# A change to a kernel

A Trainium2 kernel in raw Bass. Each change is traced through the code before it is run; then its result is given, and at the end why.

## The inputs

The reference program's inputs, by name, type and shape:

~~~text
L0_attn_x: float32 [16, 512, 128]
L0_attn_Wq: float32 [128, 128]
L0_attn_Wk: float32 [128, 128]
L0_attn_Wv: float32 [128, 128]
L0_attn_Wproj: float32 [128, 128]
L0_attn_lambda_q1: float32 [4]
L0_attn_lambda_k1: float32 [4]
L0_attn_lambda_q2: float32 [4]
L0_attn_lambda_k2: float32 [4]
L0_ffn_ln1_w: float32 [128]
L0_ffn_ln2_w: float32 [128]
L0_ffn_Wq: float32 [128, 128]
L0_ffn_Wk: float32 [128, 32]
L0_ffn_Wv: float32 [128, 32]
L0_ffn_Wo: float32 [128, 128]
L0_ffn_Wr: float32 [128, 8]
L0_ffn_Wg: float32 [8, 128, 256]
L0_ffn_Wu: float32 [8, 128, 256]
L0_ffn_Wd: float32 [8, 256, 128]
L1_attn_Wq: float32 [8, 128, 128]
L1_attn_bq: float32 [8, 128]
L1_attn_Wk: float32 [8, 128, 128]
L1_attn_bk: float32 [8, 128]
L1_attn_Wv: float32 [8, 128, 128]
L1_attn_bv: float32 [8, 128]
L1_attn_Wo: float32 [8, 128, 128]
L1_attn_bo: float32 [8, 128]
L1_attn_ln1_s: float32 [8, 128]
L1_attn_ln1_b: float32 [8, 128]
L1_attn_W1: float32 [8, 128, 512]
L1_attn_b1: float32 [8, 512]
L1_attn_W2: float32 [8, 512, 128]
L1_attn_b2: float32 [8, 128]
L1_attn_ln2_s: float32 [8, 128]
L1_attn_ln2_b: float32 [8, 128]
L1_ffn_fast_b: float32 [16, 16]
L1_ffn_w_fc: float32 [512, 128]
L1_ffn_w_proj: float32 [128, 512]
L1_ffn_u: float32 [512, 16]
L1_ffn_v: float32 [16, 128]
L1_ffn_gate: float32 []
~~~

## The kernel

This version passes the check below. Parts that the changes do not touch are left out, as marked.

~~~python
from contextlib import ExitStack
import concourse.bass as bass
from concourse import mybir
F32 = mybir.dt.float32
BF16 = mybir.dt.bfloat16
ALU = mybir.AluOpType
ACT = mybir.ActivationFunctionType
AX = mybir.AxisListType
P = 128
SEQ = 512
NT = SEQ // P
HD = 8
NH = 16
SLOT = 64
SPLIT = 6
BIG = -1.0e30
SCALE = float(HD) ** -0.5
LN_EPS = 1e-5
OFF_DIAG = {0: (512, 384), 2: (896, 128), 1: (1024, 256)}
HEAD_COLS = 1280
def ds(start, size):
    return bass.ds(start, size)
def tile_of(T, b, t):
    return T[:, ds(NT * b + t, 1), :].rearrange("p a d -> p (a d)")
def grouped_attention(nc, C, XT, H, NB):
    VD = 8
    KV = 4
    KR = 6 * HD
    RING = 5
    BUF = 3
# ... lines 31 to 37 stand in the diff
            return ctx.enter_context(nc.sbuf_tensor("ga_" + name, shape, dt))
        def sem(name):
            own.append(nc.alloc_semaphore(name="ga_" + name))
            return own[-1]
        wq = sb("wq", [P, 2, P])
        wk = sb("wk", [P, 2 * KV * HD])
        wv = sb("wv", [P, KV * HD])
        wout = sb("wout", [P, P])
        lnw = sb("lnw", [P, 1])
        rope = sb("rope", [P, 2, SEQ])
        k_rope = sb("k_rope", [2 * KV * HD, SEQ])
        pair_sum = sb("pair_sum", [2 * KV * HD, KV * HD])
        stats = sb("stats", [P, NT, 6])
        mv = sb("mv", [P, NT, 2])
        rstd = sb("rstd", [P, 4, NT])
        xn = sb("xn", [P, NT, P])
        xnT = sb("xnT", [P, SEQ])
        rotA = sb("rotA", [P, SEQ])
        rotB = sb("rotB", [P, SEQ])
        rotK = sb("rotK", [2 * KV * HD, SEQ])
        restK = sb("restK", [KV * HD, SEQ])
        partsQ = sb("partsQ", [P, 3, SEQ], BF16)
        partsK = sb("partsK", [KV * HD, 3, SEQ], BF16)
        qT = sb("qT", [P, BUF, 8, SEQ], BF16)
        kT = sb("kT", [P, BUF, KV, SEQ], BF16)
        V = sb("V", [P, BUF, NT, KV, 32])
        PT = sb("PT", [P, RING, 2, HEAD_COLS])
        bm = sb("bm", [P, NH, 9])
        mx = sb("mx", [P, NT, NH])
        mp = sb("mp", [P, NT, 2, 3, 8], BF16)
        mT = sb("mT", [48, SEQ], BF16)
        oT = sb("oT", [P, SEQ])
        rsum = sb("rsum", [P, 4 * NT])
        y = sb("y", [P, NT, P])
        yT = sb("yT", [P, SEQ])
# ... lines 73 to 80 stand in the diff
        w_loaded = sem("w_loaded")
        w_scaled = sem("w_scaled")
        ones_ready = sem("ones_ready")
        zeroed = sem("zeroed")
        stats_ready = sem("stats_ready")
        xn_ready = sem("xn_ready")
        h_ready = sem("h_ready")
        xT_filled = sem("xT_filled")
        xT_copied = sem("xT_copied")
        q_filled = sem("q_filled")
        qs_filled = sem("qs_filled")
        kk_filled = sem("kk_filled")
        k_summed = sem("k_summed")
        v_filled = sem("v_filled")
        v_taken = sem("v_taken")
        cos_done = sem("cos_done")
        sin_done = sem("sin_done")
        kk_done = sem("kk_done")
        k_taken = sem("k_taken")
        rotated = sem("rotated")
        q_two = sem("q_two")
        k_two = sem("k_two")
        q_split = sem("q_split")
        k_split = sem("k_split")
        q_stored = sem("q_stored")
        k_stored = sem("k_stored")
        m_stored = sem("m_stored")
        q_loaded = sem("q_loaded")
        k_loaded = sem("k_loaded")
        m_loaded = sem("m_loaded")
        max_filled = sem("max_filled")
        max_taken = sem("max_taken")
        shift_ready = sem("shift_ready")
        m_turned = sem("m_turned")
        mT_copied = sem("mT_copied")
        scored = sem("scored")
        probs = sem("probs")
        av_ready = sem("av_ready")
        o_copied = sem("o_copied")
        o_turned = sem("o_turned")
        o_used = sem("o_used")
        y_ready = sem("y_ready")
        yT_filled = sem("yT_filled")
        yT_copied = sem("yT_copied")
        proj_filled = sem("proj_filled")
        sum_done = sem("sum_done")
# ... lines 127 to 132 stand in the diff
                if taken[0] is not None:
                    pe.wait_ge(*taken[0])
            def turn_x(c):
                bank_free()
                pe.wait_ge(xn_ready, c + 1)
                for t in range(NT):
                    last = pe.transpose(M[:, t * P:(t + 1) * P], xn[:, t, :], C["ident"][:, :])
                last.then_inc(xT_filled, 1)
                taken[0] = (xT_copied, c + 1)
            def project_q(c):
                bank_free()
                pe.matmul(M[:, :], wq[:, 0, :], xnT[:, :], start=True, stop=True
                          ).then_inc(q_filled, 1)
                taken[0] = (cos_done, c + 1)
            def project_qs(c):
                bank_free()
                pe.matmul(M[:, :], wq[:, 1, :], xnT[:, :], start=True, stop=True
                          ).then_inc(qs_filled, 1)
                taken[0] = (sin_done, c + 1)
            def project_kk(c):
                bank_free()
                pe.matmul(M[0:2 * KV * HD, :], wk[:, :], xnT[:, :], start=True, stop=True
                          ).then_inc(kk_filled, 1)
                taken[0] = (kk_done, c + 1)
            def sum_k(c):
                bank_free()
                pe.matmul(M[0:KV * HD, :], pair_sum[:, :], rotK[:, :], start=True, stop=True
                          ).then_inc(k_summed, 1)
                taken[0] = (k_taken, c + 1)
            def project_v(c):
                bank_free()
                for t in range(NT):
                    last = pe.matmul(M[:, t * 32:(t + 1) * 32], xnT[:, t * P:(t + 1) * P], wv[:, :],
                                     start=(t == 0), stop=(t == NT - 1), skip_group_check=True)
                last.then_inc(v_filled, 1)
                taken[0] = (v_taken, c + 1)
            def turn_max(c):
                bank_free()
                pe.wait_ge(shift_ready, c + 1)
                for t in range(NT):
                    last = pe.transpose(Mb[0:48, t * P:(t + 1) * P],
                                        mp[:, t, :, :, :].rearrange("p i j h -> p (i j h)"),
                                        C["identb"][:, :])
                last.then_inc(m_turned, 1)
                taken[0] = (mT_copied, c + 1)
            def turn_o(b, g):
                bank_free()
                pe.wait_ge(o_copied, 4 * b + g + 1)
                for t in range(NT):
                    last = pe.transpose(M[:, t * P:(t + 1) * P], oT[:, t * P:(t + 1) * P],
                                        C["ident"][:, :])
                last.then_inc(o_turned, 1)
                taken[0] = (o_used, 4 * b + g + 1)
            def turn_y(p):
                bank_free()
                pe.wait_ge(y_ready, p + 1)
                for t in range(NT):
                    last = pe.transpose(M[:, t * P:(t + 1) * P], y[:, t, :],
                                        C["ident"][:, :])
                last.then_inc(yT_filled, 1)
                taken[0] = (yT_copied, p + 1)
            def project_out(p):
                bank_free()
                for t in range(NT):
                    last = pe.matmul(M[:, t * P:(t + 1) * P], yT[:, t * P:(t + 1) * P], wout[:, :],
                                     start=(t == 0), stop=(t == NT - 1), skip_group_check=True)
                last.then_inc(proj_filled, 1)
                taken[0] = (sum_done, p + 1)
            def operands(n, i, rows):
                pair, buf = n % 8, (n // 8) % BUF
                r = slice(64 * i, 64 * i + rows)
                return qT[r, buf, pair, :], kT[r, buf, pair // 2, :]
            def score(n, part):
# ... lines 206 to 221 stand in the diff
                            o, cols = LATER[j]
                            o, q0 = o - 512 * part, SEQ - cols
                        last = pe.matmul(bank[:, o:o + cols], k[:, j * P:(j + 1) * P],
                                         q[:, q0:q0 + cols], start=(part > 0),
                                         stop=(part > 0 or j == 3), skip_group_check=True)
                last.then_inc(scored, 1)
            def max_scores(n, part):
                u = 3 * n + part
# ... lines 230 to 247 stand in the diff
            def weigh(n, rounds):
                for r in rounds:
                    j, off = r // 2, r % 2
                    for c in range(4):
                        o, cols = LATER[j] if off else (j * P, P)
                        q0 = SEQ - cols if off else j * P
                        last = pe.matmul(O[32 * c:32 * c + 32, q0:q0 + cols],
                                         V[:, (n // 4) % BUF, j, n % 4, :],
                                         PT[:, (2 * n + c // 2) % RING, c % 2, o:o + cols],
                                         start=(r == 1), stop=(r == 6), skip_group_check=True)
                return last
            pe.wait_ge(w_scaled, 1)
            pe.wait_ge(zeroed, 1)
            for b in range(-3, NB + 1):
# ... lines 262 to 268 stand in the diff
                    if attending:
# ... lines 270 to 276 stand in the diff
                    if s == 5 and exists(p):
                        project_out(p)
                    if s == 6 and exists(c3):
                        project_q(c3)
                    if s == 7 and exists(c3):
                        project_qs(c3)
                    if scanning:
                        max_scores(m, 0)
                    if weighing and s % 2 == 0:
                        pe.wait_ge(probs, 6 * group + 6)
                        if group:
                            pe.wait_ge(o_copied, group)
                        weigh(group, EARLY[0])
                    if weighing and s % 2 == 1:
                        weigh(group, DIAG[0])
                    if attending:
                        score(n, 1)
                    if scanning:
                        max_scores(m, 1)
                    if s == 0 and exists(p):
                        turn_o(p, 2)
                    if s == 2 and exists(p):
                        turn_o(p, 3)
                    if s == 3 and exists(c):
                        turn_max(c)
                    if s == 4 and exists(b):
                        turn_o(b, 0)
                    if s == 5 and exists(c3):
                        turn_x(c3)
                    if s == 6 and exists(b):
                        turn_o(b, 1)
                    if s == 7 and exists(c3):
                        project_kk(c3)
                    if attending:
                        score(n, 2)
                    if scanning:
                        max_scores(m, 2)
                    if weighing and s % 2 == 0:
                        weigh(group, EARLY[1])
                    if weighing and s % 2 == 1:
                        weigh(group, DIAG[1]).then_inc(av_ready, 1)
        def act_program(act):
            def copy_xT(c):
                act.wait_ge(xT_filled, c + 1)
                if c:
                    act.wait_ge(v_filled, c)
                act.activation(xnT[:, :], M[:, :], ACT.Copy).then_inc(xT_copied, 1)
            def copy_v(c):
                act.wait_ge(v_filled, c + 1)
                if c >= BUF:
                    act.wait_ge(av_ready, 4 * (c - BUF + 1))
                act.activation(V[:, c % BUF, :, :, 0:VD].rearrange("p t h d -> p (t h) d"),
                               M[:, 0:P].rearrange("p (a d) -> p a d", d=VD), ACT.Copy
                               ).then_inc(v_taken, 1)
            def copy_max(c):
                act.wait_ge(m_turned, c + 1)
                if c:
                    act.wait_ge(m_stored, 16 * c)
                act.activation(mT[:, :], Mb[0:48, 0:SEQ], ACT.Copy).then_inc(mT_copied, 1)
            def copy_o(b, g):
                n = 4 * b + g
                act.wait_ge(av_ready, n + 1)
                if n:
                    act.wait_ge(o_turned, n)
                act.activation(oT[:, :], O[:, :], ACT.Copy).then_inc(o_copied, 1)
            def copy_yT(p):
                act.wait_ge(yT_filled, p + 1)
                act.activation(yT[:, :], M[:, :], ACT.Copy).then_inc(yT_copied, 1)
            def exponentials(n, part):
                u = 3 * n + part
                act.wait_ge(scored, u + 1)
                if part == 0 and n >= RING:
# ... lines 349 to 355 stand in the diff
            for b in range(-3, NB + 1):
                p, c, c2, c3 = b - 1, b + 1, b + 2, b + 3
                for s in range(8):
                    n = 8 * b + s + 1
                    attending = 0 <= n < 8 * NB
                    if s == 0 and exists(p):
                        copy_o(p, 2)
                    if s == 2 and exists(p):
                        copy_o(p, 3)
                    if s == 4 and exists(b):
                        copy_o(b, 0)
                    if s == 6 and exists(b):
# ... lines 368 to 374 stand in the diff
                    if attending:
                        exponentials(n, 1)
                    if s == 3 and exists(c):
                        copy_max(c)
                    if s == 5 and exists(c3):
                        copy_xT(c3)
                    if attending:
                        exponentials(n, 2)
        def pool_program(pool):
            def scales(c):
                pool.wait_ge(stats_ready, c + 1)
                pool.tensor_tensor(rstd[:, 0, :], mv[:, :, 1], C["ln_eps"][:, :], ALU.add)
                pool.drain()
                pool.tensor_tensor(rstd[:, 0, :], rstd[:, 0, :], C["half"][:, 0:NT], ALU.pow)
                pool.drain()
                pool.tensor_tensor(rstd[:, 1, :], mv[:, :, 1], rstd[:, 0, :], ALU.mult)
                pool.drain()
                pool.tensor_tensor(rstd[:, 1, :], rstd[:, 1, :], rstd[:, 0, :], ALU.mult)
                pool.drain()
                pool.tensor_tensor(rstd[:, 1, :], rstd[:, 1, :], C["ln_eps"][:, :], ALU.add)
                pool.drain()
                pool.tensor_tensor(rstd[:, 1, :], rstd[:, 1, :], C["half"][:, 0:NT], ALU.pow)
                pool.drain()
                pool.tensor_tensor(rstd[:, 2, :], rstd[:, 1, :], rstd[:, 0, :], ALU.mult)
                pool.drain()
            def normalise(c):
                if c:
                    pool.wait_ge(xT_filled, c)
                for t in range(NT):
                    last = pool.tensor_scalar(xn[:, t, :], tile_of(XT, c, t), mv[:, t, 0:1],
                                              rstd[:, 2, t:t + 1], ALU.subtract, ALU.mult)
                last.then_inc(xn_ready, 1)
            def residual(c):
                for t in range(NT):
                    last = pool.tensor_scalar(tile_of(H, c, t), tile_of(XT, c, t), mv[:, t, 0:1],
                                              rstd[:, 0, t:t + 1], ALU.subtract, ALU.mult)
                last.then_inc(h_ready, 1)
            def rotate(c):
                pool.wait_ge(sin_done, c + 1)
                pool.tensor_tensor(rotA[:, :], rotA[:, :], rotB[:, :], ALU.add).then_inc(rotated, 1)
            def third_q(c):
                pool.wait_ge(q_two, c + 1)
                pool.tensor_tensor(partsQ[:, 2, :], rotB[:, :], partsQ[:, 1, :], ALU.subtract
                                   ).then_inc(q_split, 1)
            def third_k(c):
                pool.wait_ge(k_two, c + 1)
                pool.tensor_tensor(partsK[:, 2, :], restK[:, :], partsK[:, 1, :], ALU.subtract
                                   ).then_inc(k_split, 1)
            def clip(p):
                pool.wait_ge(sum_done, p + 1)
                h = H[:, 4 * p:4 * p + 4, :]
                pool.tensor_scalar(h, h, 100.0, -100.0, ALU.min, ALU.max).then_inc(clipped, 1)
            pool.memset(kT[32:64, :, :, :], 1.0)
            pool.drain()
            pool.memset(kT[96:128, :, :, :], 1.0).then_inc(ones_ready, 1)
            pool.drain()
            for b in range(-3, NB + 1):
                p, c2, c3 = b - 1, b + 2, b + 3
                for s in range(8):
                    if s == 0 and exists(c2):
                        rotate(c2)
                    if s == 0 and exists(c2):
                        third_k(c2)
                    if s == 1 and exists(c2):
                        third_q(c2)
                    if s == 3 and exists(c3):
                        scales(c3)
                        normalise(c3)
                    if s == 5 and exists(c3):
                        residual(c3)
                    if s == 6 and exists(p):
                        clip(p)
            pool.wait_ge(clipped, NB)
        def dve_program(v):
            def measure(c):
                if c:
                    v.wait_ge(h_ready, c)
                for t in range(NT):
                    v.bn_stats(stats[:, t, :], tile_of(XT, c, t))
                v.drain()
                for t in range(NT):
                    last = v.bn_aggr(mv[:, t, :], stats[:, t, :])
                last.then_inc(stats_ready, 1)
            def cosines(c):
                v.wait_ge(q_filled, c + 1)
                v.tensor_tensor(rotA[:, :], M[:, :], rope[:, 0, :], ALU.mult).then_inc(cos_done, 1)
            def sines(c):
                v.wait_ge(qs_filled, c + 1)
                if c:
                    v.wait_ge(q_split, c)
                v.tensor_tensor(rotB[:, :], M[:, :], rope[:, 1, :], ALU.mult).then_inc(sin_done, 1)
            def rotate_k(c):
                v.wait_ge(kk_filled, c + 1)
                v.tensor_tensor(rotK[:, :], M[0:2 * KV * HD, :], k_rope[:, :], ALU.mult
                                ).then_inc(kk_done, 1)
            def split_k(c):
                v.wait_ge(k_summed, c + 1)
                if c:
                    v.wait_ge(k_stored, 48 * c)
                v.tensor_copy(partsK[:, 0, :], M[0:KV * HD, :])
                v.drain()
                v.tensor_tensor(restK[:, :], M[0:KV * HD, :], partsK[:, 0, :], ALU.subtract
                                ).then_inc(k_taken, 1)
                v.drain()
                v.tensor_copy(partsK[:, 1, :], restK[:, :]).then_inc(k_two, 1)
            def split_q(c):
                v.wait_ge(rotated, c + 1)
                if c:
                    v.wait_ge(q_stored, 48 * c)
                v.tensor_copy(partsQ[:, 0, :], rotA[:, :])
                v.drain()
                v.tensor_tensor(rotB[:, :], rotA[:, :], partsQ[:, 0, :], ALU.subtract)
                v.drain()
                v.tensor_copy(partsQ[:, 1, :], rotB[:, :]).then_inc(q_two, 1)
            def take_max(n, part):
                u = 3 * n + part
# ... lines 491 to 501 stand in the diff
                v.tensor_tensor(mx[:, 3, :], bm[:, :, 3], bm[:, :, 4], ALU.max)
                v.tensor_scalar(mx[:, 0, :], bm[:, :, 0], -1.0, None, ALU.mult)
                v.scalar_tensor_tensor(out=mx[:, 1, :], in0=bm[:, :, 1], scalar=1.0,
                                       in1=bm[:, :, 7], op0=ALU.mult, op1=ALU.max)
                v.scalar_tensor_tensor(out=mx[:, 2, :], in0=bm[:, :, 2], scalar=1.0,
                                       in1=bm[:, :, 8], op0=ALU.mult, op1=ALU.max)
                v.drain()
                v.tensor_tensor(mx[:, 3, :], mx[:, 3, :], bm[:, :, 5], ALU.max)
                v.drain()
                v.tensor_tensor(mx[:, 3, :], mx[:, 3, :], bm[:, :, 6], ALU.max)
                v.drain()
                v.tensor_scalar(mx[:, 1:4, :], mx[:, 1:4, :], -1.0, None, ALU.mult)
                v.drain()
                if c:
                    v.wait_ge(m_turned, c)
                full = mx[:, :, :].rearrange("p t (h i) -> p t i h", i=2)
                for j in range(3):
                    last = v.tensor_copy(mp[:, :, :, j, :], full)
                    if j < 2:
                        v.drain()
                        v.tensor_tensor(full, full, mp[:, :, :, j, :], ALU.subtract)
                        v.drain()
                last.then_inc(shift_ready, 1)
            def combine(b, g):
                v.wait_ge(o_turned, 4 * b + g + 1)
                o = M[:, :].rearrange("p (a d) -> p a d", d=32)
                v.reciprocal(rsum[:, :], o[:, :, VD])
                v.drain()
                if g == 0 and b:
                    v.wait_ge(yT_filled, b)
                lanes = y[:, :, 4 * VD * g:4 * VD * (g + 1)].rearrange("p t (c d) -> p t c d", d=VD)
                shares = rsum[:, :].rearrange("p (t c) -> p t c", t=NT).unsqueeze(3)
                last = v.tensor_tensor(lanes, o[:, :, 0:VD].rearrange("p (t c) d -> p t c d", t=NT),
                                       shares.to_broadcast([P, NT, 4, VD]), ALU.mult)
                last.then_inc(o_used, 1)
                if g == 3:
                    v.wait_ge(o_used, 4 * b + 4)
                    v.sem_inc(y_ready, 1)
            def add_out(p):
                v.wait_ge(proj_filled, p + 1)
                v.wait_ge(h_ready, p + 1)
                h = H[:, 4 * p:4 * p + 4, :]
                v.tensor_tensor(h, M[:, :].rearrange("p (t d) -> p t d", t=NT), h, ALU.add
                                ).then_inc(sum_done, 1)
            v.memset(V[:, :, :, :, :], 0.0)
            v.drain()
            v.memset(V[:, :, :, :, VD:VD + 1], 1.0).then_inc(zeroed, 1)
            v.wait_ge(w_loaded, 16 * 8)
            v.tensor_scalar(wq[:, :, :], wq[:, :, :], lnw[:, 0:1], None, ALU.mult)
            v.tensor_scalar(wk[:, :], wk[:, :], lnw[:, 0:1], None, ALU.mult)
            v.tensor_scalar(wv[:, :], wv[:, :], lnw[:, 0:1], None, ALU.mult).then_inc(w_scaled, 1)
# ... lines 553 to 559 stand in the diff
                    if s == 0 and exists(c2):
                        split_k(c2)
                    if s == 5 and exists(p):
                        add_out(p)
                    if s == 6 and exists(c3):
                        cosines(c3)
                    if s == 7 and exists(c3):
                        sines(c3)
                    if scanning:
                        take_max(m, 1)
                    if s == 0 and exists(c2):
                        split_q(c2)
                    if scanning:
                        take_max(m, 2)
                    if s == 0 and exists(p):
                        combine(p, 2)
                    if s == 2 and exists(p):
                        combine(p, 3)
                    if s == 2 and exists(c):
                        shift(c)
                    if s == 2 and exists(c3):
                        measure(c3)
                    if s == 4 and exists(b):
                        combine(b, 0)
                    if s == 6 and exists(b):
                        combine(b, 1)
                    if s == 7 and exists(c3):
                        rotate_k(c3)
        def sp_program(sp):
            def store_q(c):
                sp.wait_ge(q_split, c + 1)
                if c >= 2:
                    sp.wait_ge(q_loaded, 32 * (c - 1))
                sp.dma_start(stq[c % 2, :, 0:3, :], partsQ[:, 0:1, :].to_broadcast([P, 3, SEQ])
                             ).then_inc(q_stored, 16)
                sp.dma_start(stq[c % 2, :, 3:5, :], partsQ[:, 1:2, :].to_broadcast([P, 2, SEQ])
                             ).then_inc(q_stored, 16)
                sp.dma_start(stq[c % 2, :, 5:6, :], partsQ[:, 2:3, :]).then_inc(q_stored, 16)
            def store_k(c):
                sp.wait_ge(k_split, c + 1)
                if c >= 2:
                    sp.wait_ge(k_loaded, 32 * (c - 1))
                sp.dma_start(stk[c % 2, :, 0:3, :], partsK[:, 0:3, :]).then_inc(k_stored, 16)
                sp.dma_start(stk[c % 2, :, 3:5, :], partsK[:, 0:2, :]).then_inc(k_stored, 16)
                sp.dma_start(stk[c % 2, :, 5:6, :], partsK[:, 0:1, :]).then_inc(k_stored, 16)
            def load_q(c):
                sp.wait_ge(q_stored, 48 * (c + 1))
                if c >= BUF:
                    sp.wait_ge(scored, 24 * (c - BUF + 1))
                for e in range(2):
                    sp.dma_start(qT[64 * e:64 * e + KR, c % BUF, :, :],
                                 stq[c % 2].rearrange("(p e d) s n -> e (d s) p n", e=2, d=HD)[e]
                                 ).then_inc(q_loaded, 16)
            def load_k(c):
                sp.wait_ge(k_stored, 48 * (c + 1))
                for e in range(2):
                    sp.dma_start(kT[64 * e:64 * e + KR, c % BUF, :, :],
                                 stk[c % 2].rearrange("(g d) s n -> (d s) g n", d=HD)
                                 ).then_inc(k_loaded, 16)
            def store_max(c):
                sp.wait_ge(mT_copied, c + 1)
                if c >= 2:
                    sp.wait_ge(m_loaded, 32 * (c - 1))
                sp.dma_start(stm[c % 2], mT[:, :]).then_inc(m_stored, 16)
            def load_max(c):
                sp.wait_ge(m_stored, 16 * (c + 1))
                for e in range(2):
                    sp.dma_start(qT[64 * e + KR:64 * e + KR + 3, c % BUF, :, :],
                                 stm[c % 2].rearrange("(e j p) n -> e j p n", e=2, j=3)[e]
                                 ).then_inc(m_loaded, 16)
            sp.dma_start(wq[:, :, :], C["g_wq_dram"]).then_inc(w_loaded, 16)
            sp.dma_start(wk[:, :], C["g_wk_dram"]).then_inc(w_loaded, 16)
            sp.dma_start(wv[:, :], C["g_wv_dram"]).then_inc(w_loaded, 16)
            sp.dma_start(lnw[:, :], C["ln1w_dram"]).then_inc(w_loaded, 16)
            sp.dma_start(rope[:, :, :], C["g_rope_dram"]).then_inc(w_loaded, 16)
            sp.dma_start(k_rope[:, :], C["k_rope_dram"]).then_inc(w_loaded, 16)
            sp.dma_start(pair_sum[:, :], C["pair_sum_dram"]).then_inc(w_loaded, 16)
            sp.dma_start(wout[:, :], C["g_wout_dram"]).then_inc(w_loaded, 16)
            sp.wait_ge(ones_ready, 1)
            for b in range(-3, NB):
# ... lines 640 to 656 left out
def diff_attention(nc, C, XT, NB):
# ... lines 658 to 666 left out
    with ExitStack() as ctx:
        def sb(name, shape, dt=F32):
            return ctx.enter_context(nc.sbuf_tensor("da_" + name, shape, dt))
# ... lines 670 to 699 left out
        SX = ctx.enter_context(nc.psum_tensor("da_SX", [P, 2, 512], F32))
        SY = ctx.enter_context(nc.psum_tensor("da_SY", [P, 3, 512], F32))
        O = ctx.enter_context(nc.psum_tensor("da_O", [P, 512], F32))
        M = ctx.enter_context(nc.psum_tensor("da_M", [P, 2, 512], F32))
# ... lines 704 to 746 left out
        def pe_program(pe):
            def turn_x(c):
# ... lines 749 to 751 left out
                elif c == 1:
# ... lines 753 to 765 left out
            def project_qs(c):
                if c >= 2:
                    pe.wait_ge(o_used, 4 * (c - 2) + 2)
                elif c == 1:
# ... lines 770 to 873 left out
            def weigh(n, rounds):
                for r in rounds:
                    j, off = r // 2, r % 2
                    for c in range(4):
                        if off:
                            o, cols = later(c % 2)[j]
                        else:
                            o, cols = j * P, P
                        q0 = SEQ - cols if off else j * P
                        last = pe.matmul(O[32 * c:32 * c + 32, q0:q0 + cols],
                                         V[:, (n // 4) % 2, j, 2 * (n % 4) + c % 2, :],
                                         PT[:, (2 * n + c // 2) % RING, c % 2, o:o + cols],
# ... lines 886 to 954 left out
        def act_program(act):
# ... lines 956 to 965 left out
            def rms(c, x):
# ... lines 967 to 969 left out
                act.activation(rs[:, x, :], M[:, 1, :], ACT.Ln, scale=1.0 / HD,
                               bias=C["rms_eps"][:, 0:1]).then_inc(ss_taken[x], 1)
                act.drain()
                act.activation(rs[:, x, :], rs[:, x, :], ACT.Exp, scale=-0.5).then_inc(rs_ready[x], 1)
# ... lines 974 to 984 left out
            def exp_diagonal(n):
# ... lines 986 to 988 left out
                act.activation(PT[:, n % RING, :, 0:512], SX[:, :, :], ACT.Exp, scale=SCALE
                               ).then_inc(probs_x, 1)
            def exp_later(n):
                act.wait_ge(y_scored, n + 1)
                act.activation(PT[:, n % RING, :, 512:HEAD_COLS],
                               SY[:, :, :].rearrange("p a n -> p (a n)").rearrange(
                                   "p (i n) -> p i n", i=2), ACT.Exp, scale=SCALE
# ... lines 996 to 998 left out
            act.activation(lam_s[:, 2:4], lam_s[:, 0:2], ACT.Exp).then_inc(lam_exps, 1)
# ... lines 1000 to 1075 left out
        def dve_program(v):
# ... lines 1077 to 1157 left out
            v.tensor_reduce(lam_s[:, 0:2], lam[:, 0:4:2, :], AX.X, ALU.add).then_inc(lam_sums, 1)
# ... lines 1159 to 1270 left out
def expert_stage(nc, C, XT, H, NB):
    E, F = 8, 256
    FC = F // P
    with ExitStack() as ctx:
        def sb(name, shape, dt=F32):
            return ctx.enter_context(nc.sbuf_tensor("moe_" + name, shape, dt))
        def ps(name, shape, dt=F32):
            return ctx.enter_context(nc.psum_tensor("moe_" + name, shape, dt))
        def sem(name):
            return C["sems"].enter_context(nc.semaphore("moe_" + name))
# ... lines 1281 to 1321 left out
        def pe_program(pe):
# ... lines 1323 to 1334 left out
            def down(b, e, first):
                pe.wait_ge(a_ready, FC * (E * b + e) + FC)
                if not (first and e < 2):
# ... lines 1338 to 1346 left out
            def step(b, par, first, last_b):
                for e in range(E):
                    for f in range(FC):
                        if not (first and e == 0):
                            pe.wait_ge(a_ready, FC * (E * b + e) + f - 1)
                        elif f == 0:
# ... lines 1353 to 1357 left out
                    if e:
                        down(b, e - 1, first)
# ... lines 1360 to 1364 left out
                down(b, E - 1, first)
# ... lines 1366 to 1369 left out
        def act_program(act):
            def exps(c):
                act.wait_ge(top_ready, c + 1)
                act.activation(ex[:, :, :], ex[:, :, :], ACT.Exp).then_inc(ex_ready, 1)
# ... lines 1374 to 1376 left out
            def step(b, par, first, last_b):
                for e in range(E):
                    for f in range(FC):
                        n = FC * (E * b + e) + f
                        act.wait_ge(gu_filled, n + 1)
                        if not (first and e == 0):
# ... lines 1383 to 1392 left out
        def pool_program(pool):
# ... lines 1394 to 1403 left out
            def step(b, par, first, last_b):
# ... lines 1405 to 1408 left out
        def dve_program(v):
# ... lines 1410 to 1436 left out
            def weights(c, par):
# ... lines 1438 to 1448 left out
                v.tensor_reduce(esum[:, :], pick[:, :, :], AX.X, ALU.add)
# ... lines 1450 to 1465 left out
            def step(b, par, first, last_b):
                for e in range(E):
                    for f in range(FC):
                        n = FC * (E * b + e) + f
                        v.wait_ge(silu_ready, n + 1)
                        if not (first and e < 2):
# ... lines 1472 to 1509 left out
def ternary_weights(nc, C, ctx):
    def sb(name, shape):
        return ctx.enter_context(nc.sbuf_tensor("ff_" + name, shape, F32))
    W = {"wfc": sb("wfc", [P, 4, P]), "wpr": sb("wpr", [P, 512]), "uT": sb("uT", [16, 512]),
         "fbT": sb("fbT", [16, 16]), "vv": sb("vv", [16, P]), "gate": sb("gate", [P, 1])}
    return W, C["sems"].enter_context(nc.semaphore("ff_w_loaded"))
# ... lines 1516 to 1522 left out
def ternary_stage(nc, C, XT, XC, W, w_loaded, NB):
# ... lines 1524 to 1529 left out
    with ExitStack() as ctx:
        def sb(name, shape, dt=F32):
            return ctx.enter_context(nc.sbuf_tensor("ff_" + name, shape, dt))
        def ps(name, shape, dt=F32):
            return ctx.enter_context(nc.psum_tensor("ff_" + name, shape, dt))
        def sem(name):
            return C["sems"].enter_context(nc.semaphore("ff_" + name))
# ... lines 1537 to 1643 left out
        def act_program(act):
# ... lines 1645 to 1658 left out
            for b in range(NB):
                for k in range(KC):
# ... lines 1661 to 1663 left out
                    elif b:
# ... lines 1665 to 1687 left out
        def dve_program(v):
# ... lines 1689 to 1739 left out
            v.tensor_reduce(scl[:, 0:KC], wfc[:, :, :], AX.X, ALU.add, apply_absolute_value=True)
# ... lines 1741 to 1757 left out
            v.tensor_reduce(scl[:, 4:5], wpr[:, :], AX.X, ALU.add, apply_absolute_value=True)
# ... lines 1759 to 1793 left out
def to_channels(nc, C, XT, XC, NB):
    with ExitStack() as ctx:
        def sb(name, shape, dt=F32):
            return ctx.enter_context(nc.sbuf_tensor("tc_" + name, shape, dt))
        def sem(name):
            return C["sems"].enter_context(nc.semaphore("tc_" + name))
# ... lines 1800 to 1803 left out
        M = ctx.enter_context(nc.psum_tensor("tc_M", [P, 2, 512], F32))
# ... lines 1805 to 1809 left out
        def pe_program(pe):
            def step(b, par, first, last_b):
# ... lines 1812 to 1819 left out
        def act_program(act):
            def step(b, par, first, last_b):
# ... lines 1822 to 1825 left out
        def pool_program(pool):
            def step(b, par, first, last_b):
# ... lines 1828 to 1833 left out
        def dve_program(v):
# ... lines 1835 to 1843 left out
            def step(b, par, first, last_b):
# ... lines 1845 to 1863 left out
def linear_blocks(nc, C, XC, NBLK, NB):
# ... lines 1865 to 1868 left out
    with ExitStack() as ctx:
        def sb(name, shape, dt=F32):
            return ctx.enter_context(nc.sbuf_tensor("lb_" + name, shape, dt))
        def ps(name, shape, dt=F32):
            return ctx.enter_context(nc.psum_tensor("lb_" + name, shape, dt))
        def sem(name):
            return C["sems"].enter_context(nc.semaphore("lb_" + name))
# ... lines 1876 to 1971 left out
        def pe_program(pe):
# ... lines 1973 to 2003 left out
            def attention_out(i):
# ... lines 2005 to 2007 left out
                elif i == 1:
# ... lines 2009 to 2035 left out
            def down(i, k, projected):
                if k == 0:
# ... lines 2038 to 2040 left out
                    elif reused(i):
# ... lines 2042 to 2075 left out
        def act_program(act):
            def part(g, old, on):
                if on(1):
# ... lines 2079 to 2082 left out
                    act.activation(lt[:, :], fq[:, :], ACT.Ln, scale=ksum[:, 0:1],
# ... lines 2084 to 2087 left out
                    act.activation(rt[:, :], lt[:, :], ACT.Exp, scale=-1.0).then_inc(rt_ready, 1)
                elif on(0):
                    act.preload_act_table_set("natural_log_exp_and_others")
                    act.wait_ge(prm_ready, 1)
                if on(0):
# ... lines 2093 to 2095 left out
                    act.activation(eq[:, :], Q[:, :], ACT.Exp, bias=col(BQ, g)
# ... lines 2097 to 2100 left out
                    act.activation(ek[:, :], K[:, :], ACT.Exp, bias=col(BK, g)
# ... lines 2102 to 2261 left out
def layer_stack_kernel(nc, C):
    NB, NBLK = C["x_dram"].shape[0], C["bqkv_dram"].shape[0]
    NTILES = NB * NT
    with ExitStack() as sems, ExitStack() as ctx:
        def sb(name, shape, dt=F32):
            return ctx.enter_context(nc.sbuf_tensor(name, shape, dt))
        C = dict(C, sems=sems)
        XT = sb("XT", [P, NTILES, P])
        ident = sb("ident", [P, P])
        identb = sb("identb", [P, P], BF16)
# ... lines 2272 to 2275 left out
        C = dict(C, ident=ident, identb=identb, half=half, ln_eps=ln_eps, rms_eps=rms_eps, iota8=iota8)
        const_loaded = ctx.enter_context(nc.semaphore("const_loaded"))
        masks_loaded = ctx.enter_context(nc.semaphore("masks_loaded"))
        with ExitStack() as actx:
            cos = actx.enter_context(nc.sbuf_tensor("cos", [P, NT, HD], F32))
            masks = actx.enter_context(nc.sbuf_tensor("masks", [P, 2, P], F32))
            maskT = actx.enter_context(nc.sbuf_tensor("maskT", [P, 512], BF16))
            maskQ = actx.enter_context(nc.sbuf_tensor("maskQ", [P, 512], BF16))
            sins = actx.enter_context(nc.sbuf_tensor("sins", [P, 2, NT, HD], F32))
            with nc.Block() as block:
# ... lines 2286 to 2294 left out
                def _(v):
# ... lines 2296 to 2299 left out
                    v.tensor_copy(identb[:, :], ident[:, :])
                    for i, m in enumerate((maskT, maskQ)):
                        v.tensor_copy(m[:, :].rearrange("p (a n) -> p a n", a=NT),
                                      masks[:, i:i + 1, :].to_broadcast([P, NT, P]))
            A = dict(C, cos=cos, maskT=maskT, maskQ=maskQ)
            diff_attention(nc, A, XT, NB)
            H = actx.enter_context(nc.sbuf_tensor("H", [P, NTILES, P], F32))
            grouped_attention(nc, A, XT, H, NB)
            expert_stage(nc, C, XT, H, NB)
        W, ff_loaded = ternary_weights(nc, C, ctx)
        C = dict(C, ff_weights=W, ff_loaded=ff_loaded)
        with nc.sbuf_tensor("XC", [P, NB, SEQ], F32) as XC:
# ... lines 2312 to 2376 left out
    C, feed = {"lambda_init": 0.8 - 0.6 * float(np.exp(-0.3))}, {}
# ... lines 2378 to 2386 left out
~~~

## The check

Each version is built for the chip and then run in the instruction-level simulator with its race detector on. The run must end, and the outputs must be finite and agree with the reference within bounds. A version can fail by a data race, a semaphore race, a deadlock, NaN or inf, wrong values, a read of memory that it has not written, or a refusal by the build. The simulator fills memory that was never written with NaN and refuses most reads of bytes that still belong to an earlier tile.

## Change 1, to the kernel above

~~~diff
--- before.py
+++ after.py
@@ -31,7 +31,8 @@
     LATER = {0: (512, 384), 2: (896, 128), 1: (1024, 256)}
     EARLY = ((1,), (3, 5))
     DIAG = ((0, 2), (4, 6))
-    LEAD_MAX = 13
+    AHEAD = 12
+    LAST_MAX = 24 * NB - 1
     own = []
     with ExitStack() as ctx:
         def sb(name, shape, dt=F32):
@@ -73,8 +74,7 @@
         stq = nc.dram_tensor("ga_stq", (2, P, 6, SEQ), BF16, kind="Internal").ap()
         stk = nc.dram_tensor("ga_stk", (2, KV * HD, 6, SEQ), BF16, kind="Internal").ap()
         stm = nc.dram_tensor("ga_stm", (2, 48, SEQ), BF16, kind="Internal").ap()
-        SA = ctx.enter_context(nc.psum_tensor("ga_SA", [P, 4, 512], F32))
-        SM = ctx.enter_context(nc.psum_tensor("ga_SM", [P, 2, 512], F32))
+        S = ctx.enter_context(nc.psum_tensor("ga_S", [P, 6, 512], F32))
         O = ctx.enter_context(nc.psum_tensor("ga_O", [P, 512], F32))
         M = ctx.enter_context(nc.psum_tensor("ga_M", [P, 512], F32))
         Mb = M[:, :].bitcast(BF16)
@@ -127,6 +127,12 @@
         clipped = sem("clipped")
         def exists(c):
             return 0 <= c < NB
+        def score_banks(u):
+            first = 2 * (2 * u % 3)
+            return S[:, first:first + 2, :]
+        def max_banks(u):
+            first = 2 * ((2 * u + 1) % 3)
+            return S[:, first:first + 2, :]
         def pe_program(pe):
             taken = [None]
             def bank_free():
@@ -206,16 +212,20 @@
                 u = 3 * n + part
                 if n % 8 == 0 and part == 0:
                     pe.wait_ge(m_loaded, 32 * (n // 8 + 1))
-                if u >= 2:
-                    pe.wait_ge(probs, u - 1)
+                max_before = u + 3 * AHEAD - 2
+                if max_before <= LAST_MAX:
+                    pe.wait_ge(max_taken, max_before + 1)
+                else:
+                    pe.wait_ge(probs, u - 2)
+                banks = score_banks(u)
                 if part == 0:
                     for i in range(2):
-                        pe.matmul(SA[:, 2 * (u % 2) + i, :], C["identb"][:, :], C["maskT"][:, :],
+                        pe.matmul(banks[:, i, :], C["identb"][:, :], C["maskT"][:, :],
                                   start=True, stop=False, skip_group_check=True)
                 for j in ((0, 1, 2, 3), (0, 2), (1,))[part]:
                     for i in range(2):
                         q, k = operands(n, i, KR + 3)
-                        bank = SA[:, 2 * (u % 2) + i, :]
+                        bank = banks[:, i, :]
                         if part == 0:
                             o, cols, q0 = j * P, P, j * P
                         else:
@@ -230,18 +240,22 @@
                 if n % 8 == 0 and part == 0:
                     pe.wait_ge(q_loaded, 32 * (n // 8 + 1))
                     pe.wait_ge(k_loaded, 32 * (n // 8 + 1))
-                if u:
-                    pe.wait_ge(max_taken, u)
+                score_before = u - 3 * AHEAD - 1
+                if score_before >= 0:
+                    pe.wait_ge(probs, score_before + 1)
+                elif u >= 3:
+                    pe.wait_ge(max_taken, u - 2)
+                banks = max_banks(u)
                 if part == 0:
                     for i in range(2):
-                        pe.matmul(SM[:, i, :], C["identb"][:, :], C["maskQ"][:, :], start=True,
+                        pe.matmul(banks[:, i, :], C["identb"][:, :], C["maskQ"][:, :], start=True,
                                   stop=False, skip_group_check=True)
                 for a, o in ((0, 0), (1, P), (2, 2 * P), (3, 3 * P)) if part == 0 else (
                         (3, 0), (1, 3 * P)) if part == 1 else ((2, 0),):
                     for i in range(2):
                         q, k = operands(n, i, KR)
                         k0, cols = (a * P, P) if part == 0 else (0, a * P)
-                        last = pe.matmul(SM[:, i, o:o + cols], q[:, a * P:(a + 1) * P],
+                        last = pe.matmul(banks[:, i, o:o + cols], q[:, a * P:(a + 1) * P],
                                          k[:, k0:k0 + cols], start=(part > 0),
                                          stop=(part > 0 or a == 3), skip_group_check=True)
                 last.then_inc(max_filled, 1)
@@ -262,7 +276,7 @@
                 p, c, c2, c3 = b - 1, b + 1, b + 2, b + 3
                 for s in range(8):
                     n = 8 * b + s + 1
-                    m = 8 * b + s + LEAD_MAX
+                    m = 8 * b + s + 1 + AHEAD
                     group = 4 * b + s // 2 - 1
                     attending, scanning = 0 <= n < 8 * NB, 0 <= m < 8 * NB
                     weighing = 0 <= group < 4 * NB
@@ -270,7 +284,7 @@
                         score(n, 0)
                     if s == 0 and exists(c2):
                         sum_k(c2)
-                    if s == 1 and exists(c2):
+                    if s == 2 and exists(c2):
                         project_v(c2)
                     if s == 4 and exists(p):
                         turn_y(p)
@@ -349,7 +363,7 @@
                     act.wait_ge(av_ready, (n - RING) // 2 + 1)
                 lo, hi = ((0, 512), (512, 1024), (1024, 1280))[part]
                 act.activation(PT[:, n % RING, :, lo:hi],
-                               SA[:, 2 * (u % 2):2 * (u % 2) + 2, 0:hi - lo], ACT.Exp, scale=SCALE
+                               score_banks(u)[:, :, 0:hi - lo], ACT.Exp, scale=SCALE
                                ).then_inc(probs, 1)
             act.preload_act_table_set("natural_log_exp_and_others")
             act.wait_ge(zeroed, 1)
@@ -368,7 +382,7 @@
                         copy_o(b, 1)
                     if attending:
                         exponentials(n, 0)
-                    if s == 1 and exists(c2):
+                    if s == 2 and exists(c2):
                         copy_v(c2)
                     if s == 4 and exists(p):
                         copy_yT(p)
@@ -491,11 +505,11 @@
                 v.wait_ge(max_filled, u + 1)
                 h = 2 * (n % 8)
                 if part == 2:
-                    v.tensor_reduce(bm[:, h:h + 2, 8], SM[:, :, 0:256], AX.X, ALU.max
+                    v.tensor_reduce(bm[:, h:h + 2, 8], max_banks(u)[:, :, 0:256], AX.X, ALU.max
                                     ).then_inc(max_taken, 1)
                 else:
                     v.tensor_reduce(bm[:, h:h + 2, 4 * part:4 * part + 4],
-                                    SM[:, :, :].rearrange("p i (a n) -> p i a n", n=P), AX.X,
+                                    max_banks(u).rearrange("p i (a n) -> p i a n", n=P), AX.X,
                                     ALU.max).then_inc(max_taken, 1)
             def shift(c):
                 v.drain()
@@ -553,7 +567,7 @@
             for b in range(-3, NB + 1):
                 p, c, c2, c3 = b - 1, b + 1, b + 2, b + 3
                 for s in range(8):
-                    m = 8 * b + s + LEAD_MAX
+                    m = 8 * b + s + 1 + AHEAD
                     scanning = 0 <= m < 8 * NB
                     if scanning:
                         take_max(m, 0)
~~~

### Trace

1. The hunks in order.
 - Constants: `LEAD_MAX = 13` goes; `AHEAD = 12` and `LAST_MAX = 24 * NB - 1` come.
 - PSUM: `SA` (4 banks) and `SM` (2) become `S` (6).
 - New helpers: `score_banks(u)` is pair 2u % 3, `max_banks(u)` is pair (2u+1) % 3.
 - `score`: the wait on `probs` becomes `max_taken`, or `probs` at the tail; writes go to `banks`.
 - `max_scores`: the wait on `max_taken` becomes `probs`, or `max_taken` at the head.
 - PE loop: `m = 8 * b + s + 1 + AHEAD`; `project_v(c2)` moves from s=1 to s=2.
 - ACT: `exponentials` reads `score_banks(u)`; `copy_v(c2)` moves from s=1 to s=2.
 - DVE: `take_max` reads `max_banks(u)`; the same `m`.

2. Names and operands. 1 + 12 equals 13, so `m` is unchanged. `S` takes 6 × 2 KiB, with `O` and `M` eight banks in all, as before. The helpers are defined ahead of the engine programs and use only `S`. Each matmul still writes one bank, `banks[:, i, :]`, with at most 512 columns. ACT reads `[:, :, 0:hi - lo]`, widths 512, 512 and 256; DVE reads 512 or 256. The widths written match: score part 1 fills 384 + 128, part 2 fills 256; max part 1 fills 384 + 128, part 2 fills 256. No unwritten column is read.

3. Does the rotation hold? PE order in a step is score 0, max 0, score 1, max 1, score 2, max 2, with m = n + 12. Number slots t = 2u for score u, and t = 2(u−36) + 1 for max u. As 72 is a multiple of 3, `max_banks` gives t % 3 and `score_banks` gives t % 3. The pair's previous user is therefore slot t−3 if it exists, otherwise t−6.

4. Are score's waits on that user? Slot 2u − 3 is max u + 34, and `max_before = u + 3 * AHEAD - 2` is u + 34.
 - u=0: max 34, pair 69 % 3 = 0; score 0 is pair 0. Wait `max_taken` ≥ 35.
 - u=1: max 35, pair 71 % 3 = 2; score 1 is pair 2.
 - u=30: max 64, pair 129 % 3 = 0; score 30 is pair 0.
 - Tail: with NB = 4, `LAST_MAX` = 95. Score 61 waits for max 95 (pair 191 % 3 = 2, 122 % 3 = 2). Score 62 has no max 96, so `probs` ≥ 60, which is score 59: 118 % 3 = 1 and 124 % 3 = 1. The pair agrees and slot t−3 is empty.
 - With NB = 1 the first wait would be `probs` ≥ −2. NB comes from `x_dram` and its value is left out; from NB = 2 on, `max_before` for u = 0 (34) lies within 47. At NB = 1 the pairs are free anyway, since score 0 waits `m_loaded`, which follows every `take_max`.

5. Are max's waits on that user? Slot 2(u−36) − 2 is score u − 37, and `score_before = u - 3 * AHEAD - 1` is the same.
 - u=0, 1, 2: no earlier user and no wait.
 - u=3: `max_taken` ≥ 1, max 0, pair 1; max 3 is pair 7 % 3 = 1.
 - u=36: `max_taken` ≥ 34, max 33, pair 67 % 3 = 1; max 36 is pair 73 % 3 = 1.
 - u=37: `probs` ≥ 1, score 0, pair 0; max 37 is pair 75 % 3 = 0.
 Each overwrite waits on the increment attached to the last read. The PSUM page of the Trainium skill makes two engines in one bank and quadrant an error; ACT, DVE and PE are on different pairs whenever no wait separates them.

6. Can score's new wait on DVE close a cycle? Score(n,0) needs take_max(m−1,1), score(n,1) needs take_max(m−1,2), score(n,2) needs take_max(m,0).
 - Ahead of take_max(·,1) stand `split_k` (s0), `add_out` (s5), `cosines` (s6) and `sines` (s7). Their PE sources, `sum_k`, `project_out`, `project_q` and `project_qs`, are issued right after score(n,0) of that same step, hence earlier.
 - Ahead of take_max(·,2) stands `split_q` at s0, which needs Pool's `rotate`, that is `sin_done` from the preceding s7.
 - Ahead of the next step's take_max(m,0) stand `combine`, `shift`, `measure` and `rotate_k`. `combine` needs `turn_o` and `rotate_k` needs `project_kk`, both between max 1 and score 2 of the earlier step. `measure` needs `h_ready` from Pool at s5 one block earlier.
 Every source precedes the PE wait, so no cycle here.

7. Can max's new wait on ACT close one? Max(m,0) needs exponentials(n−1,2), max(m,1) needs exponentials(n,0), max(m,2) needs exponentials(n,1).
 - exponentials(n,0) waits `av_ready` ≥ (n−5)//2 + 1. At s=2, b=1, n=11 that is 4; PE group 3 ends at s=1. Good.
 - `copy_o` at even s needs the group finished in the preceding odd step. Good.
 - `copy_yT` (s4) precedes exponentials(n,1); PE's `turn_y` follows score(n,0), before any max of that step.
 - `copy_max` (s3) and `copy_xT` (s5) precede exponentials(n,2) only; `turn_max` and `turn_x` come after max(m,1), which needs exponentials(n,0) alone. Good.

8. Is `copy_v` a trap? It waits `av_ready` ≥ 4(c − 2) = 4b for c = b + 2 ≥ 3. Group 4b−1 increments at the end of PE step s=1. At the old place, exponentials(n,1) would stand behind that increment while max(m,2) of s=1 needs it: a cycle. At s=2 the increment is already past, so the move removes the cycle.

9. What does the move do to `M`, `xnT` and `V`? `project_v` at s=2 finds `taken` set by `turn_o(p, 2)` (`o_used`, DVE s0), or by `sum_k` (`k_taken`) when p does not exist. Then `turn_o(p, 3)`, later in s=2, waits `v_taken`; ACT reaches `copy_v` after exponentials(n,0), whose score is already issued, so it is met. `copy_xT(c3)` at s=5 waits `v_filled` ≥ c3, the project_v of this block, before overwriting `xnT`. Block b+2's V is first read two blocks later, after PE has waited `v_taken` at its next `M` use. V's old buffer, (b−1) % 3, was last read by group 4b−1.

10. Start-up and staging. First max is at b=−2, s=3; it waits `q_loaded` and `k_loaded`, fed by s=0 and s=1 work of that block. `load_q(c)` waits `scored` ≥ 24(c−2); for c = b + 2 that is 24b, reached at b−1, s=6, before max needs block c at s=3. SP's loop order is left out, but its lines are not altered. `shift(c)` at s=2 follows take_max of head pair 8b+15, the block's last, since `m` is unchanged. PE running two max tiles ahead touches only `S`, as `bm` is written by DVE alone.

11. Weighing. No fault was found: every bank pair's reuse waits on its last reader, and the two directions of waiting nest in all four queues. The riskiest access is the score write into a pair just read by DVE; `pe.wait_ge(max_taken, max_before + 1)` closes it. The residual risk is a cycle through SP's unprinted order, or NB = 1. The forecast is a pass.

Verdict before the run: it passes the check (chance of passing: 89 in 100).

### Result

The version passed the check. It also gave the right result on a Trainium2 chip.

## Why change 1 passed

A near version deadlocked:

~~~text
DeadlockException: Deadlock detected!
simulate(): machine quiescent with 49 timeline(s) still parked — deadlock:
  core 0 I-16904: parked on SemWait { wait: SyncWait { sync_type: semaphore, id: 139, ant_name: Some("ga_av_ready"), wait_mode: sem_ge_imm, wait_value: Some(4), wait_reg: None }, receive_overhead_ns: 8 }
  core 0 I-18183: parked on SemWait { wait: SyncWait { sync_type: semaphore, id: 106, ant_name: Some("ga_stats_ready"), wait_mode: sem_ge_imm, wait_value: Some(5), wait_reg: None }, receive_overhead_ns: 35 }
[cut]
~~~

From that version to this one:

~~~diff
--- before.py
+++ after.py
@@ -285,5 +285,5 @@
                     if s == 0 and exists(c2):
                         sum_k(c2)
-                    if s == 1 and exists(c2):
+                    if s == 2 and exists(c2):
                         project_v(c2)
                     if s == 4 and exists(p):
@@ -383,5 +383,5 @@
                     if attending:
                         exponentials(n, 0)
-                    if s == 1 and exists(c2):
+                    if s == 2 and exists(c2):
                         copy_v(c2)
                     if s == 4 and exists(p):
~~~

The easiest break was a cycle between ACT and PE through `av_ready`. In the near version, `copy_v(3)` sits at b=1, s=1, ahead of `exponentials(10, 1)`, and waits for `av_ready` ≥ 4. PE supplies the fourth increment only after `weigh(3, DIAG[1])`, at the end of that same step. Before it comes `max_scores(22, 2)`: u=68, `score_before` = 31, so `probs` ≥ 32, which is `exponentials(10, 1)`. ACT waits for PE and PE for ACT.

The message shows I-16904 parked on `ga_av_ready` at 4. Four ACT calls can wait for 4 (`copy_v(3)`, `copy_o(0, 3)`, `exponentials(11, 0)` and `exponentials(12, 0)`); the earliest in queue order is `copy_v(3)`, so that is the likely one. The park on `ga_stats_ready` at 5 is Pool's `scales(4)`, likely a consequence.

The line that keeps it right is `if s == 2 and exists(c2):` before `copy_v(c2)`: group 3 then ends one step earlier. `project_v` moves with it; moving `copy_v` alone is not run.

The kernel before the change had both calls at s=1 safely: `max_scores(22, 2)` waited only for `max_taken`, and `score(10, 2)` only for `probs` ≥ 31, `exponentials(10, 0)`. The deciding rule comes from the code: a wait must not stand in a queue ahead of work that its own increment needs. The bank-pair waits hold too.

The trace in hindsight. The forecast was right. Step 8 decided it: it derived the cycle of the old `copy_v` place from `av_ready` ≥ 4b and `max_scores(m, 2)`, which the near run bears out. The pair arithmetic of steps 4 and 5 and the cross-queue waits of steps 6 and 7 recount correctly. Step 10 rested on SP's left-out loop order, and step 4 on an unprinted NB. The near message waits for `ga_stats_ready` 5, so `scales(4)` exists and NB is at least 5, which removes the NB = 1 doubt. The pass settles that SP's order closes no cycle in this run.

To carry over. When a buffer rotation makes PE wait on ACT's progress where it had waited only on DVE, check every ACT call queued ahead of that progress for a wait on a PE increment issued later in the same step.
